# A change to a kernel

A Trainium2 kernel in raw Bass. Each change is traced through the code before it is run; then its result is given, and at the end why.

## The inputs

From the reference program:

~~~python
kernel_name = 'mk_gnn_ffn_d1_gnn_r32_7e50d7'
~~~

The reference program's inputs, by name, type and shape:

~~~text
x: float32 [3125, 256]
src: int32 [50000]
dst: int32 [50000]
L0_gnn_conv_weight: float32 [256, 256]
L0_gnn_conv_bias: float32 [256]
L0_gnn_self_weight: float32 [256, 256]
L0_gnn_bias: float32 [256]
L0_gnn_gamma: float32 [256]
L0_gnn_beta: float32 [256]
L0_ffn_gate_w: float32 [256, 8]
L0_ffn_gate_b: float32 [8]
L0_ffn_w1: float32 [8, 256, 1024]
L0_ffn_b1: float32 [8, 1024]
L0_ffn_w2: float32 [8, 1024, 256]
L0_ffn_b2: float32 [8, 256]
~~~

## The kernel

This version passes the check below. Parts that the changes do not touch are left out, as marked.

~~~python
from contextlib import ExitStack
from math import ceil
import concourse.bass as bass
from concourse import mybir
ALU = mybir.AluOpType
ACT = mybir.ActivationFunctionType
AX_X = mybir.AxisListType.X
F32 = mybir.dt.float32
F32R = mybir.dt.float32r
BF16 = mybir.dt.bfloat16
I32 = mybir.dt.int32
NT = 25
MARGIN = 4
BATCH = 8
DPG = 2
TB = 3
XG = 5
EPS = 1e-5
ROUND = 12582912.0
NOWHERE = 1.0e6
FLT_MAX = 3.4028234663852886e38
CAPACITY_FACTOR = 1.25
INFINITE = 1.0e4
LG = 4
T_BANKS = (5, 6, 7)
TURN = 3
E_BANKS = (4, 1)
L_BANKS = (2, 3)
def gnn_then_moe(nc, x, src, dst, conv_w, conv_b, self_w, self_b, gamma, beta,
                 gate_w, gate_b, w1, b1, w2, b2, out):
    N, D = x.shape
    E = src.shape[0]
    NX, _, F = w1.shape
    NP = N // NT
    NCH = E // NP
    CPT = NCH // NT
    WIN = CPT + 2 * MARGIN
    RING = 2 * CPT
    NB = WIN // BATCH
    KD = D // 128
    KF = F // 128
    CAP = max(1, ceil(CAPACITY_FACTOR * N / NX))
    SLOTS = 512
    SP4 = ceil(CAP / 4)
    SC = 4 * SP4
    TOK, PRB, RES = D, D + 1, D + 4
    ROW = RES + D
    GRP = 100
    NG = NCH // GRP
    HALVES = ((0, KD * F), (KD * F, KD * F + KF * D))
    BN_POOL = (1, 2, 3)
    ROUTES = ((0, 3 * LG), (3 * LG, NT))
    NQ = ceil(NT / LG)
    TX = NT // XG
    DC = NCH // (XG * DPG)
    NDEG = XG * DPG
    def owner(t):
        if t // TX == XG - 1:
            return "dve"
        return "pool" if t // TX >= 1 and t % TX >= 2 else "act"
    def h2_count(who, tiles):
        return sum(owner(t) == who for t in range(tiles))
    assert NT * NP == N and NCH * NP == E and CPT * NT == NCH and SC <= SLOTS
    assert WIN % BATCH == 0 and MARGIN * 2 == BATCH and NT % 2 == 1 and NX % 2 == 0
    table = nc.dram_tensor("message_table", (N, D), F32).ap()
    slots = nc.dram_tensor("dispatched_rows", (NX * SLOTS, ROW), F32).ap()
    with ExitStack() as ctx:
        def sb(name, shape, dt=F32):
            return ctx.enter_context(nc.sbuf_tensor(name, shape, dt))
        def sem(name):
            return ctx.enter_context(nc.semaphore(name))
        FB = 4
        part_a, part_b, part_c, part_d = 52 * 1024, NT * D * FB, RING * D * FB, 12 * 1024
        part_e = 2 * (KD * F + KF * D) * FB
        part_f = (KD * F + KF * D) * FB
        arena_at = ceil(nc.sbuf_base / 32) * 32
        sb("arena", [128, (part_a + part_b + part_c + part_d + part_e + part_f) // FB])
        class Part:
            def __init__(self, start, size):
                self.at, self.end = arena_at + start, arena_at + start + size
            def place(self, name, shape, dt=F32):
                size = 2 if dt == BF16 else 4
                for n in shape[1:]:
                    size *= n
                t = nc.alloc_sbuf_tensor_at(name, shape, dt, offset=self.at)
                self.at += ceil(size / 32) * 32
                assert self.at <= self.end, name
                return t
        starts = [0, part_a, part_a + part_b, part_a + part_b + part_c, part_a + part_b + part_c + part_d,
                  part_a + part_b + part_c + part_d + part_e]
        def part(n):
            return Part(starts[n], (part_a, part_b, part_c, part_d, part_e, part_f)[n])
        XY = part(0).place("XY", [NP, NT, ROW])
        Y = XY[:, :, 0:D]
        X = XY[:, :, RES:ROW]
        Z = part(1).place("Z", [NP, NT, D])
        G = part(2).place("G", [NP, RING, D])
        OH = part(3).place("OH", [NP, WIN, NP])
# ... lines 99 to 109 left out
        p = part(2)
        lgT = p.place("lgT", [NX, 2, LG * NP])
        t8a = p.place("t8a", [NP, NT, NX])
        t8b = p.place("t8b", [NP, NT, NX])
        raw = part(5).place("raw", [128, KD * F + KF * D])
        w_hi, w_lo = [], []
# ... lines 116 to 122 left out
        R = p.place("R", [SP4, 2, 4, D])
# ... lines 124 to 132 left out
        def w1_of(a):
            return a[:, 0:KD * F].rearrange("p (k f) -> p k f", k=KD)
        def w2_of(a):
            return a[:, KD * F:].rearrange("p (k d) -> p k d", k=KF)
        empty = sb("empty", [SP4, 1, ROW])
        ident = sb("ident", [128, 128])
# ... lines 139 to 163 left out
        std = sb("std", [NP, NT])
        rstd = sb("rstd", [NP, NT])
        nmr = sb("nmr", [NP, NT])
        rstd1 = sb("rstd1", [NP, NT])
        sqdeg = sb("sqdeg", [NT, NP])
# ... lines 169 to 175 left out
        bnr = sb("bnr", [NP, 4, D])
        lg = sb("lg", [NP, NT, NX])
        pick = sb("pick", [NP, NT, NX], BF16)
        v25 = sb("v25", [NP, 5, NT])
        slot_i = sb("slot_i", [NP, NT], I32)
        tok_i = sb("tok_i", [SP4, 2, 4], I32)
        PS = ctx.enter_context(nc.psum_tensor("PS", [128, 8, 512], F32))
# ... lines 183 to 215 left out
        out_init = sem("out_init")
        var2_ready, std2_ready, nmr_ready, h2_turned, h2T_ready = (
            sem(s) for s in ("var2_ready", "std2_ready", "nmr_ready", "h2_turned", "h2T_ready"))
        h2_ready = {who: sem(f"h2_ready_{who}") for who in ("act", "pool", "dve")}
        logits_done, logits_copied, logits_turned = (
            sem(s) for s in ("logits_done", "logits_copied", "logits_turned"))
        shifted, exped, picked, counted, slots_ready, probs_ready, scattered = (
            sem(s) for s in ("shifted", "exped", "picked", "counted", "slots_ready", "probs_ready", "scattered"))
        raw_ld = [sem(f"raw_ld{half}") for half in range(2)]
        w_hi_ready, w_lo_ready = sem("w_hi_ready"), sem("w_lo_ready")
# ... lines 226 to 232 left out
        NCONST = 10
        block = ctx.enter_context(nc.Block())
        def one(n):
            return bass.ds(n, 1)
        def hold(eng, s, n):
            eng.wait_ge(s, n)
            eng.sem_inc(passed, 1)
        def past(n):
            return n + 1
        def free(g, k):
            return TX * g + max(0, k - 1)
        @block.sync
        def _(sp):
            def edge_list(a):
                return a.rearrange("(k p j) -> p k j", k=NG, j=NP)
            sp.dma_start(erow[:, 0], edge_list(dst)).then_inc(dst_ld, 16)
            xt = x.rearrange("(t p) d -> p t d", p=NP)
# ... lines 250 to 253 left out
            def weights(e, first=False):
                sources = (w1[one(e)].rearrange("a (k p) f -> p (a k) f", p=128),
                           w2[one(e)].rearrange("a (k p) d -> p (a k) d", p=128))
                for half, (place, source) in enumerate(zip((w1_of(raw), w2_of(raw)), sources)):
                    if not first:
                        sp.wait_ge(w_hi_ready, 2 * e - 1 + half)
                        sp.wait_ge(w_lo_ready, 2 * e - 1 + half)
                    sp.dma_start(place, source).then_inc(raw_ld[half], 16)
            def load_rows(e, b):
                sp.dma_start(R[:, b], slots[bass.ds(e * SLOTS, SC), 0:D]
                             .rearrange("(p j) c -> p j c", j=4)).then_inc(r_ld[b], 16)
            def load_tail(e, b):
                sp.dma_start(tail[:, b], slots[bass.ds(e * SLOTS, SC), D:ROW]
                             .rearrange("(p j) c -> p j c", j=4)).then_inc(tail_ld[b], 16)
            weights(0, True)
            sp.wait_ge(consts, NCONST)
            for e in range(NX):
                sp.dma_start(slots[e * SLOTS:e * SLOTS + SC, :].rearrange("(p j) c -> p j c", j=4),
                             empty[:].to_broadcast([SP4, 4, ROW])).then_inc(empties_stored, 16)
            tt = table.rearrange("(t p) d -> p t d", p=NP)
            for g in range(XG):
# ... lines 275 to 287 left out
            sp.wait_ge(out_init, 16 * XG)
            sp.dma_start(b2row[:], b2.rearrange("(a e) d -> a e d", a=1).to_broadcast([SP4, NX, D])).then_inc(b2_ld, 16)
            def inputs(e, b):
                sp.wait_ge(r_turned, e - 1)
                load_rows(e, b)
                weights(e)
            def tokens(e, i, b):
                sp.wait_ge(y_ready, e - 1)
                load_tail(e, b)
                sp.wait_ge(placed[b], 64 * i)
                sp.sem_inc(yb_free, 1)
# ... lines 299 to 310 left out
        def _(pool):
# ... lines 312 to 344 left out
            pool.tensor_tensor(Y[:, a:z, :], Y[:, a:z, :],
                               dinv[:, a:z].unsqueeze(2).to_broadcast([NP, TX, D]), ALU.mult).then_inc(y_scaled[4], 1)
            pool.wait_ge(table_stored, 16 * XG)
            def gather_half(half, i):
# ... lines 349 to 385 left out
            for n, g in enumerate(BN_POOL):
                piece = Z[:, g * TX:(g + 1) * TX, :]
                pool.tensor_tensor(piece, piece, bnr[:, 2].unsqueeze(1).to_broadcast([NP, TX, D]),
                                   ALU.mult).then_inc(pool_step, 1)
                pool.wait_ge(pool_step, 4 + n)
                pool.tensor_tensor(piece, piece, bnr[:, 3].unsqueeze(1).to_broadcast([NP, TX, D]),
                                   ALU.add).then_inc(bn_part, 1)
            for t in range(NT):
                if owner(t) == "pool":
                    pool.wait_ge(nmr_ready, 2 + t // TX + 1)
                    pool.tensor_scalar(Y[:, t, :], X[:, t, :], rstd[:, t:t + 1], nmr[:, t:t + 1],
                                       ALU.mult, ALU.add).then_inc(h2_ready["pool"], 1)
            for n, (t0, t1) in enumerate(ROUTES):
                pool.wait_ge(slots_ready, n + 1)
                pool.wait_ge(probs_ready, n + 1)
                for who in h2_ready:
                    if h2_count(who, t1) > 0:
                        pool.wait_ge(h2_ready[who], h2_count(who, t1))
                for t in range(t0, t1):
                    if t == 0:
                        pool.wait_ge(empties_stored, 16 * NX)
                    pool.indirect_dma_start(
                        out=slots, out_offset=bass.IndirectOffsetOnAxis(ap=slot_i[:, t:t + 1], axis=0),
                        in_=XY[:, t, :], in_offset=None,
                        bounds_check=NX * SLOTS - 1, oob_is_err=False).then_inc(scattered, 16)
            pool.wait_ge(scattered, 16 * NT)
            pool.wait_ge(out_init, 16 * XG)
            def low_parts(e, b):
                for half, (a, z) in enumerate(HALVES):
                    hold(pool, w_hi_ready, 2 * e + half + 1)
                    pool.tensor_tensor(w_lo[b][:, a:z], raw[:, a:z], w_hi[b][:, a:z].bitcast(F32),
                                       ALU.subtract).then_inc(w_lo_ready, 1)
            def place_rows(e, b):
                hold(pool, y_ready, e + 1)
                for j in range(4):
                    pool.indirect_dma_start(
                        out=out, out_offset=bass.IndirectOffsetOnAxis(ap=tok_i[:, b, j:j + 1], axis=0),
                        in_=yb[:, b, j, :], in_offset=None,
                        bounds_check=N - 1, oob_is_err=False).then_inc(placed[b], 16)
# ... lines 425 to 432 left out
        def _(act):
# ... lines 434 to 436 left out
            for c, v in enumerate((conv_b, self_b, gamma, beta)):
                act.dma_start(rows[:, c], v.rearrange("(a d) -> a d", a=1).to_broadcast([NP, D])).then_inc(rows_ld, 16)
            act.dma_start(wg[:], gate_w.rearrange("(k p) e -> p k e", p=128)).then_inc(gate_ld, 16)
            act.dma_start(gb[:], gate_b.rearrange("(e a) -> e a", a=1)).then_inc(gate_ld, 16)
# ... lines 441 to 448 left out
            def copy_hT(g, k):
                act.wait_ge(h_turned, past(TX * g + k + 1))
                act.wait_ge(xw_done, past(free(g, k)))
                act.activation(hT[:, k % 2], PS[:, 3 + k % 2, 0:KD * NP].rearrange("p (k n) -> p k n", k=KD),
                               ACT.Copy).then_inc(hT_ready, 1)
            def copy_xw(g, k):
                act.wait_ge(xw_done, past(TX * g + k + 1))
                act.activation(Y[:, one(TX * g + k), :].rearrange("p a d -> p (a d)"), PS[0:NP, 5 + k % 2, 0:D],
                               ACT.Copy).then_inc(xw_copied, 1)
# ... lines 458 to 463 left out
            def layernorm(g, first, k):
                act.wait_ge(h_turned, past(TX * (g - 1) + k + 1))
                t = one(first + k)
                act.activation(h5[:, k], X[:, t, :].rearrange("p a d -> p (a d)"), ACT.Identity, bias=nmr[:, t],
                               scale=rstd[:, t]).then_inc(h_ready, 1)
            act.wait_ge(nmr_ready, 1)
            for k in range(TX):
                layernorm(XG, 0, k)
# ... lines 472 to 481 left out
            def stage(i, half, first=False):
                if not first:
                    for s in range(half * CPT, (half + 1) * CPT):
                        act.wait_ge(gathered[s], 16 * i)
                act.activation(idx[:, half * CPT:(half + 1) * CPT],
                               srcT[:, bass.ds(RING * i + half * CPT, CPT)], ACT.Copy).then_inc(idx_staged, 1)
            stage(0, 0, True)
            stage(0, 1, True)
            def copy_self(g, first, k):
                act.wait_ge(xw_done, past(TX * g + k + 1))
                act.activation(Z[:, one(first + k), :].rearrange("p a d -> p (a d)"), PS[0:NP, 5 + k % 2, 0:D],
                               ACT.Copy).then_inc(xw_copied, 1)
            def second_lap(g, first, last=False):
                for k in range(TX):
                    copy_hT(g, k)
                    if k >= 1:
                        copy_self(g, first, k - 1)
                    if not last:
                        layernorm(g + 1, first + TX, k)
                copy_self(g, first, TX - 1)
            with act.Fori(XG, 2 * XG - 1) as g:
                second_lap(g, TX * (g - XG))
            second_lap(2 * XG - 1, NT - TX, last=True)
            def high_parts(e, b):
                for half, (a, z) in enumerate(HALVES):
                    act.wait_ge(raw_ld[half], 16 * (e + 1))
                    act.activation(w_hi[b][:, a:z], raw[:, a:z], ACT.Copy).then_inc(w_hi_ready, 1)
            def square(t, b, done):
                act.wait_ge(dev_ready, t + 1)
                act.activation(dev[:, b, 1], dev[:, b, 0], ACT.Square).then_inc(done, 1)
            def two_squares(i):
                stage(i, 0)
                square(2 * i - 2, 0, squared)
                stage(i, 1)
                square(2 * i - 1, 1, squared)
            two_squares(1)
            act.wait_ge(missed, 1)
            high_parts(0, 0)
            with act.Fori(2, NT // 2) as i:
                two_squares(i)
            stage(NT // 2, 0)
            square(NT - 3, 0, squared)
            square(NT - 2, 1, squared)
            square(NT - 1, 0, squared)
            act.wait_ge(flag_ready, 1)
            late = act.value_load(flag[0:1, 0:1], min_val=0, max_val=E)
            with act.If(late > 0):
                with act.Fori(0, NT) as t:
                    act.wait_ge(fx_dev, t + 1)
                    act.activation(dev[:, 0, 1], dev[:, 0, 0], ACT.Square).then_inc(fx_squared, 1)
            act.wait_ge(bn_scale, 1)
            act.activation(bnr[:, 1], bnr[:, 0], ACT.Sqrt, bias=eps[0:NP, 0:1]).then_inc(bnstd, 1)
            act.wait_ge(gate_ld, 32)
            def copy_h2T(t):
                act.wait_ge(h2_turned, t + 1)
                if t >= TB:
                    act.wait_ge(logits_done, t - TB + 1)
                act.activation(hT[:, t % TB], PS[:, T_BANKS[t % TB], 0:KD * NP].rearrange("p (k n) -> p k n", k=KD),
                               ACT.Copy).then_inc(h2T_ready, 1)
            def copy_logits(q):
                n = min(LG, NT - LG * q)
                act.wait_ge(logits_done, LG * q + n)
                if q >= 2:
                    act.wait_ge(logits_turned, q - 1)
                act.activation(lgT[:, q % 2, 0:n * NP], PS[0:NX, E_BANKS[q % 2], 0:n * NP], ACT.Identity,
                               bias=gb[:]).then_inc(logits_copied, 1)
            def copy_tile(t):
                copy_h2T(t)
                if t % LG == AFTER - 1 and t >= LG:
                    copy_logits(t // LG - 1)
            AFTER = 2
            for g in range(XG):
                act.wait_ge(var2_ready, g + 1)
                act.activation(std[:, g * TX:(g + 1) * TX], mv[:, g * TX:(g + 1) * TX, 1], ACT.Sqrt,
                               bias=eps[0:NP, 0:1]).then_inc(std2_ready, 1)
                if g >= 1:
                    for t in range((g - 1) * TX, g * TX):
                        copy_tile(t)
                if g < XG - 1:
                    act.wait_ge(nmr_ready, 2 + g + 1)
                for t in range(g * TX, (g + 1) * TX):
                    if owner(t) == "act":
                        act.activation(Y[:, t, :], X[:, t, :], ACT.Identity, bias=nmr[:, t:t + 1],
                                       scale=rstd[:, t:t + 1]).then_inc(h2_ready["act"], 1)
            def exp_part(n):
                t0, t1 = ROUTES[n]
                act.wait_ge(shifted, n + 1)
                act.activation(t8b[:, t0:t1], t8a[:, t0:t1], ACT.Exp).then_inc(exped, 1)
            for t in range((XG - 1) * TX, NT):
                copy_tile(t)
                if t == NT - 1 - TURN:
                    exp_part(0)
            for q in range(NQ - 2, NQ):
                copy_logits(q)
            exp_part(1)
            act.wait_ge(b1_ready, 1)
            def high_rows(e):
                act.wait_ge(r_turned, e + 1)
                act.activation(buf_hi[:], PS[:, 0:KD, 0:SC], ACT.Copy).then_inc(buf_hi_ready, 1)
            def hidden(e):
                for f in range(KF):
                    act.wait_ge(hid_done, KF * e + f + 1)
                    act.wait_ge(hid_lo_ready, past(KF * e + f - 1) if f >= 2 else past(KF * e))
                    act.activation(hid[:, f % 2], PS[:, 2 + f % 2, 0:SC], ACT.Relu,
                                   bias=b1c[:, one(KF * e + f)]).then_inc(hid_relu, 1)
                    act.wait_ge(hid_relu, KF * e + f + 1)
                    act.wait_ge(ffn_done, past(e))
                    act.activation(hid_hi[:, f], hid[:, f % 2], ACT.Copy).then_inc(hid_hi_ready, 1)
            high_rows(0)
            act.wait_ge(scattered, 16 * NT)
            act.wait_ge(out_init, 16 * XG)
            hidden(0)
            high_parts(1, 1)
            high_rows(1)
            with act.Fori(1, NX // 2) as i:
                for b in range(2):
                    hidden(2 * i - 1 + b)
                    high_rows(2 * i + b)
                    high_parts(2 * i + b, b)
            hidden(NX - 1)
        @block.tensor
        def _(pe):
            for s in (h_turned, xw_done, ffn_done):
                pe.sem_inc(s, 1)
            pe.sem_inc(deg_counted, DPG)
            pe.wait_ge(ident_ready, 1)
            idn = ident[0:NP, 0:NP]
            def turn_edges(which):
                pe.wait_ge(erow_conv, which + 1)
                for k in range(NG):
                    mm = pe.transpose(PS[0:NP, which, k * GRP:(k + 1) * GRP], erow_f[:, which, k],
                                      ident[0:GRP, 0:GRP])
                mm.then_inc(erow_turned, 1)
            turn_edges(0)
            def turn_h(g, k):
                pe.wait_ge(h_ready, TX * g + k + 1)
                pe.wait_ge(hT_ready, past(free(g, k)))
                for c in range(KD):
                    mm = pe.transpose(PS[:, 3 + k % 2, c * NP:(c + 1) * NP], h5[:, k, c * 128:(c + 1) * 128], idn)
                mm.then_inc(h_turned, 1)
            def times_w(g, k, which):
                pe.wait_ge(hT_ready, past(TX * g + k + 1))
                pe.wait_ge(xw_copied, past(free(g, k)))
                for c in range(KD):
                    mm = pe.matmul(PS[0:NP, 5 + k % 2, 0:D], hT[:, k % 2, c], wcs[:, c, which * D:(which + 1) * D],
                                   start=(c == 0), stop=(c == KD - 1))
                mm.then_inc(xw_done, 1)
            def count(g, b):
                pe.wait_ge(onehot_deg, DPG * g + b + 1)
                for k in range(DC):
                    mm = pe.matmul(PS[0:NT, 2, 0:NP], onq[:, b, :, k], onr[:, b, :, k],
                                   start=False, stop=False, skip_group_check=True)
                mm.then_inc(deg_counted, 1)
# ... lines 635 to 672 left out
            def sum_dev(t, b, ready, stop=False):
                pe.wait_ge(ready, t + 1)
                for c in range(2):
                    mm = pe.matmul(PS[0:NP, 2 + c, 0:D], ones[:], dev[:, b, c], start=False, stop=stop,
                                   skip_group_check=True)
                return mm
            def zero_sums():
                for c in range(2):
                    pe.matmul(PS[0:NP, 2 + c, 0:D], nought[:], rows[:, 0], start=True, stop=False,
                              skip_group_check=True)
# ... lines 683 to 688 left out
            def two_tiles(i):
                aggregate(2 * i, 0, -MARGIN, 0, WIN, i)
                sum_dev(2 * i - 2, 0, squared).then_inc(dev_summed, 1)
                aggregate(2 * i + 1, 1, half, 0, WIN, i)
                sum_dev(2 * i - 1, 1, squared).then_inc(dev_summed, 1)
            two_tiles(1)
            pe.wait_ge(missed, 1)
            pe.matmul(PS[0:1, 7, 0:1], ones[:, 0:1], missing[:], start=True, stop=True).then_inc(missed_sum, 1)
            with pe.Fori(2, NT // 2) as i:
                two_tiles(i)
            aggregate(NT - 1, 0, -MARGIN, 0, CPT + MARGIN, NT // 2)
            sum_dev(NT - 3, 0, squared).then_inc(dev_summed, 1)
            sum_dev(NT - 2, 1, squared).then_inc(dev_summed, 1)
            sum_dev(NT - 1, 0, squared, stop=True).then_inc(dev_summed, 1)
            pe.wait_ge(flag_ready, 1)
            late = pe.value_load(flag[0:1, 0:1], min_val=0, max_val=E)
            with pe.If(late > 0):
                with pe.Fori(0, NCH) as c:
                    with pe.Fori(0, NT) as t:
                        pe.wait_ge(fx_gathered, 16 * (c + 1))
                        pe.wait_ge(fx_onehot, NT * c + t + 1)
                        pe.matmul(PS[0:NP, 4, 0:D], OH[:, 0], G[:, 0, :], start=True, stop=True).then_inc(fx_mm, 1)
                zero_sums()
                with pe.Fori(0, NT) as t:
                    sum_dev(t, 0, fx_squared).then_inc(fx_summed, 1)
            pe.wait_ge(gate_ld, 32)
            def turn_h2(t):
                pe.wait_ge(h2_ready[owner(t)], h2_count(owner(t), t + 1))
                if t >= TB:
                    pe.wait_ge(h2T_ready, t - TB + 1)
                for k in range(KD):
                    mm = pe.transpose(PS[:, T_BANKS[t % TB], k * NP:(k + 1) * NP], Y[:, t, k * 128:(k + 1) * 128], idn)
                mm.then_inc(h2_turned, 1)
            def logits(t):
                q, n = t // LG, t % LG
                pe.wait_ge(h2T_ready, t + 1)
                if n == 0 and q >= 2:
                    pe.wait_ge(logits_copied, q - 1)
                for k in range(KD):
                    mm = pe.matmul(PS[0:NX, E_BANKS[q % 2], n * NP:(n + 1) * NP], wg[:, k], hT[:, t % TB, k],
                                   start=(k == 0), stop=(k == KD - 1))
                mm.then_inc(logits_done, 1)
            def turn_logits(q):
                pe.wait_ge(logits_copied, q + 1)
                for t in range(LG * q, min(NT, LG * (q + 1))):
                    mm = pe.transpose(PS[0:NP, L_BANKS[t >= ROUTES[1][0]], t * NX:(t + 1) * NX],
                                      lgT[:, q % 2, (t % LG) * NP:(t % LG + 1) * NP], ident[0:NX, 0:NX])
                mm.then_inc(logits_turned, 1)
            def count_tokens(n):
                t0, t1 = ROUTES[n]
                pe.wait_ge(picked, n + 1)
                counts = PS[0:NP, 0, 0:NT * NX].rearrange("p (t e) -> p t e", e=NX)
                pe.matmul(counts[:, t0:t1], upper[:], pick[:, t0:t1], start=True, stop=False, skip_group_check=True)
                for t in range(t1 - 1):
                    a = max(t + 1, t0)
                    mm = pe.matmul(counts[:, a:t1], ones_bf[:], pick[:, t].unsqueeze(1).to_broadcast([NP, t1 - a, NX]),
                                   start=False, stop=(t == t1 - 2), skip_group_check=True)
                mm.then_inc(counted, 1)
            for t in range(NT):
                turn_h2(t)
                if t >= TB - 1:
                    done = t - TB + 1
                    logits(done)
                    if done % LG == 2 and done >= LG:
                        turn_logits(done // LG - 1)
                if t == NT - 1 - TURN:
                    count_tokens(0)
            for t in range(NT - TB + 1, NT):
                logits(t)
            for q in range(NQ - 2, NQ):
                turn_logits(q)
            count_tokens(1)
            def turn_rows(e, i, b):
                pe.wait_ge(r_ld[b], 16 * (i + 1))
                for j in range(4):
                    for k in range(KD):
                        mm = pe.transpose(PS[:, k, j * SP4:(j + 1) * SP4], R[:, b, j, k * 128:(k + 1) * 128],
                                          ident[0:SP4, 0:SP4])
                mm.then_inc(r_turned, 1)
            def hidden(e, b):
                pe.wait_ge(buf_hi_ready, e + 1)
                pe.wait_ge(buf_lo_ready, e + 1)
                pe.wait_ge(w_hi_ready, 2 * e + 1)
                pe.wait_ge(w_lo_ready, 2 * e + 1)
                h, l = w1_of(w_hi[b]), w1_of(w_lo[b])
                for f in range(KF):
                    cols = slice(f * 128, (f + 1) * 128)
                    if f >= 2:
                        pe.wait_ge(hid_relu, KF * e + f - 1)
                    for k in range(KD):
                        pe.matmul(PS[:, 2 + f % 2, 0:SC], h[:, k, cols], buf_hi[:, k], start=(k == 0), stop=False)
                        pe.matmul(PS[:, 2 + f % 2, 0:SC], h[:, k, cols], buf_lo[:, k], start=False, stop=False)
                        mm = pe.matmul(PS[:, 2 + f % 2, 0:SC], l[:, k, cols], buf_hi[:, k],
                                       start=False, stop=(k == KD - 1))
                    mm.then_inc(hid_done, 1)
            def results(e, b):
                pe.wait_ge(w_hi_ready, 2 * e + 2)
                pe.wait_ge(w_lo_ready, 2 * e + 2)
                pe.wait_ge(y_copied, past(4 * e))
                h, l = w2_of(w_hi[b]), w2_of(w_lo[b])
                for f in range(KF):
                    pe.wait_ge(hid_lo_ready, past(KF * e + f + 1))
                    for j in range(4):
                        cols = slice(j * SP4, (j + 1) * SP4)
                        o = PS[0:SP4, 4 + j, 0:D]
                        pe.matmul(o, hid_hi[:, f, cols], h[:, f], start=(f == 0), stop=False)
                        pe.matmul(o, hid_hi[:, f, cols], l[:, f], start=False, stop=False)
                        mm = pe.matmul(o, hid_lo[:, f, cols], h[:, f], start=False, stop=(f == KF - 1))
                mm.then_inc(ffn_done, 1)
            turn_rows(0, 0, 0)
            hidden(0, 0)
            turn_rows(1, 0, 1)
            results(0, 0)
            with pe.Fori(1, NX // 2) as i:
                hidden(2 * i - 1, 1)
                turn_rows(2 * i, i, 0)
                results(2 * i - 1, 1)
                hidden(2 * i, 0)
                turn_rows(2 * i + 1, i, 1)
                results(2 * i, 0)
            hidden(NX - 1, 1)
            results(NX - 1, 1)
        @block.vector
        def _(dve):
            done = [0]
            def link(ins):
                done[0] += 1
                ins.then_inc(dve_step, 1)
                dve.wait_ge(dve_step, done[0])
            def flat(a):
                return a.rearrange("p a d -> p (a d)")
            for s in (y_copied, hid_lo_ready):
                dve.sem_inc(s, 1)
# ... lines 822 to 824 left out
            def layer_stats(g, ready):
                for t in range(g * TX, (g + 1) * TX):
                    ins = dve.bn_stats(stats[:, t], X[:, t, :])
                link(ins)
                for t in range(g * TX, (g + 1) * TX):
                    ins = dve.bn_aggr(mv[:, t], stats[:, t])
                ins.then_inc(ready, 1)
            def layer_rstd(g, root):
                dve.wait_ge(root, g + 1)
                return dve.reciprocal(rstd[:, g * TX:(g + 1) * TX], std[:, g * TX:(g + 1) * TX])
            for g in range(XG):
                dve.wait_ge(x_ld[g], 16)
                layer_stats(g, var_ready)
                if g == 0:
                    dve.wait_ge(erow_turned, 1)
                    link(dve.tensor_copy(dstT[:], PS[0:NP, 0, 0:NCH]))
                    link(dve.tensor_scalar(qf[:], dstT[:], 1.0 / NP, 0.5 / NP - 0.5, ALU.mult, ALU.add))
                    link(dve.tensor_scalar(rf[:], qf[:], ROUND, None, ALU.add))
                    link(dve.tensor_scalar(qf[:], rf[:], ROUND, None, ALU.subtract))
                    dve.tensor_copy(q_bf[:], qf[:])
                    link(dve.scalar_tensor_tensor(out=r_bf[:], in0=qf[:], scalar=-float(NP), in1=dstT[:],
                                                  op0=ALU.mult, op1=ALU.add))
                if g == 1:
                    dve.wait_ge(src_ld, 16)
# ... lines 849 to 853 left out
            dve.wait_ge(rstd_ready, NT)
            dve.scalar_tensor_tensor(out=nmr[:], in0=mv[:, :, 0], scalar=-1.0, in1=rstd[:], op0=ALU.mult,
                                     op1=ALU.mult).then_inc(nmr_ready, 1)
            dve.tensor_scalar(rstd1[:], rstd[:], 1.0, None, ALU.add).then_inc(nmr_ready, 1)
            def layernorm(g, first):
                dve.wait_ge(h_turned, past(TX * g))
                for k in range(TX):
                    dve.tensor_scalar(h5[:, k], flat(X[:, one(first + k), :]), mv[:, one(first + k), 0],
                                      rstd[:, one(first + k)], ALU.subtract, ALU.mult).then_inc(h_ready, 1)
            with dve.Fori(0, XG) as g:
                layernorm(g, TX * g)
                for b in range(DPG):
                    dve.wait_ge(deg_counted, DPG * g + b + 1)
                    c = bass.ds(DC * (DPG * g + b), DC)
                    dve.tensor_tensor(onq[:, b], q_bf[:, c].unsqueeze(1).to_broadcast([NP, NT, DC]), lanes[:, 0:NT],
                                      ALU.is_equal)
                    dve.tensor_tensor(onr[:, b], r_bf[:, c].unsqueeze(1).to_broadcast([NP, NP, DC]), lanes[:],
                                      ALU.is_equal).then_inc(onehot_deg, 1)
            dve.wait_ge(degsqrt_turned, 1)
            dve.reciprocal(dinv[:], PS[0:NP, 0, 0:NT]).then_inc(dinv_ready, 1)
            dve.wait_ge(dinv_ready, 1)
            dve.wait_ge(xw_copied, past(NT))
            for g in range(2):
                a, z = g * TX, (g + 1) * TX
                dve.tensor_tensor(Y[:, a:z, :], Y[:, a:z, :], dinv[:, a:z].unsqueeze(2).to_broadcast([NP, TX, D]),
                                  ALU.mult).then_inc(y_scaled[g], 1)
            def onehot_tile(t, par, skip, end, first=False):
                n = end - skip
                dve.tensor_scalar(dloc[:, par, skip:end], dstT[:, bass.ds(CPT * t - MARGIN + skip, n)],
                                  tile0[:, one(t)], None, ALU.subtract).then_inc(dloc_ready, 1)
                dve.wait_ge(dloc_ready, t + 1)
                for b in range(NB):
                    if not first:
                        dve.wait_ge(batch_done, NB * (t - 1) + b + 1)
                    for k in range(max(skip, b * BATCH), min(end, (b + 1) * BATCH)):
                        ins = dve.tensor_scalar(OH[:, k], lane[:], dloc[:, par, k:k + 1], None, ALU.is_equal)
                    ins.then_inc(onehots, 1)
            onehot_tile(0, 0, MARGIN, WIN, first=True)
            dve.wait_ge(nmr_ready, 2)
            dve.wait_ge(rows_ld, 64)
            link(dve.tensor_tensor(bnr[:, 0], rows[:, 0], rows[:, 1], ALU.add))
            with dve.Fori(XG, 2 * XG) as g:
                first = TX * (g - XG)
                dve.wait_ge(h_ready, TX * (g + 1))
                for k in range(TX):
                    t = one(first + k)
                    ins = dve.tensor_scalar(flat(X[:, t, :]), flat(X[:, t, :]), rstd1[:, t], nmr[:, t],
                                            ALU.mult, ALU.add)
                ins.then_inc(xh_ready, 1)
                dve.wait_ge(xw_copied, past(TX * (g + 1)))
                piece = Z[:, bass.ds(first, TX), :]
                dve.tensor_tensor(piece, piece, bnr[:, 0].unsqueeze(1).to_broadcast([NP, TX, D]), ALU.add) \
                   .then_inc(z_biased, 1)
            for g in range(XG):
                dve.wait_ge(y_scaled[g], TX if g in (2, 3) else 1)
            dve.wait_ge(z_biased, XG)
            def own_messages(t):
                dve.scalar_tensor_tensor(out=flat(Z[:, one(t), :]), in0=flat(Y[:, one(t), :]), scalar=dinv[:, one(t)],
                                         in1=flat(Z[:, one(t), :]), op0=ALU.mult, op1=ALU.add).then_inc(own_added, 1)
            def finish_tile(t, par):
                dve.wait_ge(own_added, t + 1)
                dve.wait_ge(batch_done, NB * (t + 1))
                dve.scalar_tensor_tensor(out=flat(Z[:, one(t), :]), in0=PS[0:NP, par, 0:D], scalar=dinv[:, one(t)],
                                         in1=flat(Z[:, one(t), :]), op0=ALU.mult, op1=ALU.add).then_inc(z_done, 1)
            def deviate(t, b, first=False):
                if not first:
                    dve.wait_ge(dev_summed, t - 1)
                dve.tensor_tensor(dev[:, b, 0], flat(Z[:, one(t), :]), shift[:], ALU.subtract).then_inc(dev_ready, 1)
            dve.memset(nought[:], 0.0)
            link(dve.memset(XY[:, :, D:RES], 0.0))
            link(dve.tensor_copy(XY[:, :, TOK], tokid[:]))
            own_messages(0)
            onehot_tile(1, 1, 0, WIN)
# ... lines 927 to 940 left out
            link(dve.tensor_tensor(qf[:], dstT[:], hi[:], ALU.is_ge))
            link(dve.tensor_tensor(rf[:], rf[:], qf[:], ALU.add))
            dve.reduce_sum(missing[:], rf[:], axis=AX_X).then_inc(missed, 1)
            link(dve.scalar_tensor_tensor(out=qf[:], in0=dstT[:], scalar=1.0, in1=rf[:], op0=ALU.add, op1=ALU.mult))
            link(dve.tensor_scalar(qf[:], qf[:], -1.0, None, ALU.add))
            dve.wait_ge(missed_sum, 1)
            dve.tensor_copy(flag[:], PS[0:1, 7, 0:1]).then_inc(flag_ready, 1)
# ... lines 948 to 964 left out
            deviate(NT - 2, 1)
            finish_tile(NT - 1, 0)
            dve.wait_ge(z_done, NT)
            deviate(NT - 1, 0)
            late = dve.value_load(flag[0:1, 0:1], min_val=0, max_val=E)
            with dve.If(late > 0):
                with dve.Fori(0, NCH) as c:
                    dve.tensor_scalar(fx_loc[:], tile0[:], -1.0, qf[:, one(c)], ALU.mult, ALU.add) \
                       .then_inc(fx_located, 1)
                    dve.tensor_copy(fx_idx[:], srcT[:, one(c)]).then_inc(fx_staged, 1)
                    with dve.Fori(0, NT) as t:
                        dve.wait_ge(fx_located, c + 1)
                        dve.tensor_scalar(OH[:, 0], lane[:], fx_loc[:, one(t)], None, ALU.is_equal) \
                           .then_inc(fx_onehot, 1)
                        dve.wait_ge(fx_mm, NT * c + t + 1)
                        dve.scalar_tensor_tensor(out=flat(Z[:, one(t), :]), in0=PS[0:NP, 4, 0:D],
                                                 scalar=dinv[:, one(t)], in1=flat(Z[:, one(t), :]),
                                                 op0=ALU.mult, op1=ALU.add).then_inc(fx_added, 1)
                        dve.wait_ge(fx_added, NT * c + t + 1)
                dve.wait_ge(dev_summed, NT)
                with dve.Fori(0, NT) as t:
                    dve.tensor_tensor(dev[:, 0, 0], flat(Z[:, one(t), :]), shift[:], ALU.subtract).then_inc(fx_dev, 1)
                    hold(dve, fx_summed, t + 1)
            dve.wait_ge(dev_summed, NT)
            link(dve.tensor_scalar(bnr[:, 3], PS[0:NP, 2, 0:D], 1.0 / N, None, ALU.mult))
            dve.tensor_tensor(shift[:], shift[:], bnr[:, 3], ALU.add)
            link(dve.tensor_tensor(bnr[:, 2], bnr[:, 3], bnr[:, 3], ALU.mult))
            dve.scalar_tensor_tensor(out=bnr[:, 0], in0=PS[0:NP, 3, 0:D], scalar=1.0 / N, in1=bnr[:, 2],
                                     op0=ALU.mult, op1=ALU.subtract).then_inc(bn_scale, 1)
            dve.wait_ge(bnstd, 1)
            link(dve.reciprocal(bnr[:, 2], bnr[:, 1]))
            link(dve.tensor_tensor(bnr[:, 2], bnr[:, 2], rows[:, 2], ALU.mult))
            link(dve.tensor_tensor(bnr[:, 3], shift[:], bnr[:, 2], ALU.mult))
            dve.tensor_tensor(bnr[:, 3], rows[:, 3], bnr[:, 3], ALU.subtract).then_inc(bn_rows, 1)
            dve.wait_ge(bn_rows, 1)
            def layer_norms(g):
                link(layer_rstd(g, std2_ready))
                a, z = g * TX, (g + 1) * TX
                dve.scalar_tensor_tensor(out=nmr[:, a:z], in0=mv[:, a:z, 0], scalar=-1.0, in1=rstd[:, a:z],
                                         op0=ALU.mult, op1=ALU.mult).then_inc(nmr_ready, 1)
            def scale_and_shift(g):
                piece = Z[:, g * TX:(g + 1) * TX, :]
                link(dve.tensor_tensor(piece, piece, bnr[:, 2].unsqueeze(1).to_broadcast([NP, TX, D]), ALU.mult))
                link(dve.tensor_tensor(piece, piece, bnr[:, 3].unsqueeze(1).to_broadcast([NP, TX, D]), ALU.add))
            scale_and_shift(0)
            for g in range(XG):
                a, z = g * TX, (g + 1) * TX
                if g in BN_POOL:
                    dve.wait_ge(bn_part, g - BN_POOL[0] + 1)
                dve.scalar_tensor_tensor(out=X[:, a:z, :], in0=Z[:, a:z, :], scalar=0.0, in1=X[:, a:z, :],
                                         op0=ALU.max, op1=ALU.add).then_inc(x2_ready, 1)
                dve.wait_ge(x2_ready, g + 1)
                layer_stats(g, var2_ready)
                if g >= 1:
                    layer_norms(g - 1)
                if g == 1:
                    scale_and_shift(XG - 1)
            layer_norms(XG - 1)
            dve.wait_ge(nmr_ready, 2 + XG)
            for t in range(NT):
                if owner(t) == "dve":
                    dve.tensor_scalar(Y[:, t, :], X[:, t, :], rstd[:, t:t + 1], nmr[:, t:t + 1],
                                      ALU.mult, ALU.add).then_inc(h2_ready["dve"], 1)
            counts = PS[0:NP, 0, 0:NT * NX].rearrange("p (t e) -> p t e", e=NX)
            def route(n):
                t0, t1 = ROUTES[n]
                nt = t1 - t0
                best, total, chosen, place, lost = (v25[:, c, t0:t1] for c in range(5))
                def wide(a):
                    return a.unsqueeze(2).to_broadcast([NP, nt, NX])
                logit = PS[0:NP, L_BANKS[n], 0:NT * NX].rearrange("p (t e) -> p t e", e=NX)[:, t0:t1]
                work, picks = lg[:, t0:t1], pick[:, t0:t1]
                dve.wait_ge(logits_turned, ceil(t1 / LG))
                link(dve.tensor_reduce(best, logit, AX_X, ALU.max))
                dve.tensor_tensor(t8a[:, t0:t1], logit, wide(best), ALU.subtract).then_inc(shifted, 1)
                link(dve.tensor_tensor(work, logit, wide(best), ALU.is_equal))
                link(dve.tensor_tensor(work, work, rank[:, t0:t1], ALU.mult))
                link(dve.tensor_reduce(chosen, work, AX_X, ALU.max))
                dve.tensor_tensor(picks, work, wide(chosen), ALU.is_equal).then_inc(picked, 1)
                dve.wait_ge(picked, n + 1)
                dve.wait_ge(counted, n + 1)
                link(dve.tensor_tensor(work, counts[:, t0:t1], picks, ALU.mult))
                link(dve.tensor_reduce(place, work, AX_X, ALU.add))
                dve.tensor_scalar(lost, place, float(CAP), NOWHERE, ALU.is_gt, ALU.mult)
                link(dve.scalar_tensor_tensor(out=place, in0=chosen, scalar=-float(SLOTS), in1=place,
                                              op0=ALU.mult, op1=ALU.add))
                dve.scalar_tensor_tensor(out=slot_i[:, t0:t1], in0=place, scalar=float(NX * SLOTS - 1), in1=lost,
                                         op0=ALU.add, op1=ALU.add).then_inc(slots_ready, 1)
            def probabilities(n):
                t0, t1 = ROUTES[n]
                dve.wait_ge(exped, n + 1)
                link(dve.tensor_reduce(v25[:, 1, t0:t1], t8b[:, t0:t1], AX_X, ALU.add))
                dve.reciprocal(XY[:, t0:t1, PRB], v25[:, 1, t0:t1]).then_inc(probs_ready, 1)
            for n in range(len(ROUTES)):
                route(n)
                probabilities(n)
            def low_rows(e):
                dve.wait_ge(buf_hi_ready, e + 1)
                dve.tensor_tensor(buf_lo[:], PS[:, 0:KD, 0:SC], buf_hi[:].bitcast(F32),
                                  ALU.subtract).then_inc(buf_lo_ready, 1)
            def low_hidden(e):
                for f in range(KF):
                    dve.wait_ge(hid_hi_ready, KF * e + f + 1)
                    dve.tensor_tensor(hid_lo[:, f], hid[:, f % 2], hid_hi[:, f].bitcast(F32),
                                      ALU.subtract).then_inc(hid_lo_ready, 1)
            base, LINKS = done[0], 7
            def take_results(e, b):
                dve.wait_ge(ffn_done, past(e + 1))
                dve.wait_ge(yb_free, e + 1)
                for j in range(4):
                    dve.tensor_tensor(yb[:, b, j], PS[0:SP4, 4 + j, 0:D], flat(b2row[:, one(e), :]),
                                      ALU.add).then_inc(y_copied, 1)
            def finish(e, i, b):
                n = 0
                def then(ins):
                    nonlocal n
                    n += 1
                    ins.then_inc(dve_step, 1)
                    hold(dve, dve_step, LINKS * e + (base + n))
                hold(dve, tail_ld[b], 16 * (i + 1))
                dve.tensor_copy(tok_i[:, b], tail[:, b, :, TOK - D])
                dve.wait_ge(y_copied, past(4 * e + 4))
                for j in range(4):
                    ins = dve.tensor_scalar(yb[:, b, j], yb[:, b, j], tail[:, b, j, PRB - D:PRB - D + 1], None,
                                            ALU.mult)
                then(ins)
                y = yb[:, b].rearrange("p j d -> p (j d)")
                then(dve.tensor_scalar(fin_a[:], y, FLT_MAX, None, ALU.is_le))
                then(dve.scalar_tensor_tensor(out=fin_b[:], in0=y, scalar=-FLT_MAX, in1=fin_a[:],
                                              op0=ALU.is_ge, op1=ALU.subtract))
                then(dve.tensor_scalar(fin_b[:], fin_b[:], INFINITE, None, ALU.mult))
                then(dve.scalar_tensor_tensor(out=fin_a[:].bitcast(I32), in0=y, scalar=-FLT_MAX, in1=fin_a[:],
                                              op0=ALU.is_ge, op1=ALU.mult))
                then(dve.copy_predicated(fin_b[:], fin_a[:].bitcast(I32), y))
                then(dve.tensor_tensor(yb[:, b], fin_b[:].rearrange("p (j d) -> p j d", j=4),
                                       tail[:, b, :, RES - D:ROW - D], ALU.add))
                dve.sem_inc(y_ready, 1)
                assert n == LINKS
            low_rows(0)
            low_hidden(0)
            low_rows(1)
            dve.wait_ge(b2_ld, 16)
            with dve.Fori(1, NX // 2) as i:
                take_results(2 * i - 2, 0)
                low_hidden(2 * i - 1)
                low_rows(2 * i)
                finish(2 * i - 2, i - 1, 0)
                take_results(2 * i - 1, 1)
                low_hidden(2 * i)
                low_rows(2 * i + 1)
                finish(2 * i - 1, i - 1, 1)
            take_results(NX - 2, 0)
            low_hidden(NX - 1)
# ... lines 1118 to 1120 left out
INPUTS = ["x", "src", "dst", "L0_gnn_conv_weight", "L0_gnn_conv_bias", "L0_gnn_self_weight", "L0_gnn_bias",
          "L0_gnn_gamma", "L0_gnn_beta", "L0_ffn_gate_w", "L0_ffn_gate_b", "L0_ffn_w1", "L0_ffn_b1",
          "L0_ffn_w2", "L0_ffn_b2"]
def kernel(**inputs):
# ... lines 1125 to 1129 left out
    for name in INPUTS:
        a = np.ascontiguousarray(inputs[name])
        arrays[f"in_{name}"] = a
        args.append(nc.dram_tensor(f"in_{name}", a.shape, mybir.dt.from_np(a.dtype), kind="ExternalInput").ap())
    shape = arrays["in_x"].shape
    args.append(nc.dram_tensor("out", shape, F32, kind="ExternalOutput").ap())
    gnn_then_moe(nc, *args)
    r = run_bass_kernel_spmd(nc, [arrays], core_ids=[0])
    return r.results[0]["out"]
~~~

## The check

Each version is built for the chip and then run in the instruction-level simulator with its race detector on. The run must end, and the outputs must be finite and agree with the reference within bounds. A version can fail by a data race, a semaphore race, a deadlock, NaN or inf, wrong values, a read of memory that it has not written, or a refusal by the build. The simulator fills memory that was never written with NaN and refuses most reads of bytes that still belong to an earlier tile.

## Change 1, to the kernel above

~~~diff
--- before.py
+++ after.py
@@ -23,7 +23,7 @@
 INFINITE = 1.0e4
 LG = 4
 T_BANKS = (5, 6, 7)
-TURN = 3
+TURN = 4
 E_BANKS = (4, 1)
 L_BANKS = (2, 3)
 def gnn_then_moe(nc, x, src, dst, conv_w, conv_b, self_w, self_b, gamma, beta,
@@ -549,7 +549,7 @@
                 copy_h2T(t)
                 if t % LG == AFTER - 1 and t >= LG:
                     copy_logits(t // LG - 1)
-            AFTER = 2
+            AFTER = 1
             for g in range(XG):
                 act.wait_ge(var2_ready, g + 1)
                 act.activation(std[:, g * TX:(g + 1) * TX], mv[:, g * TX:(g + 1) * TX, 1], ACT.Sqrt,
@@ -1019,19 +1019,12 @@
                     layer_norms(g - 1)
                 if g == 1:
                     scale_and_shift(XG - 1)
-            layer_norms(XG - 1)
-            dve.wait_ge(nmr_ready, 2 + XG)
-            for t in range(NT):
-                if owner(t) == "dve":
-                    dve.tensor_scalar(Y[:, t, :], X[:, t, :], rstd[:, t:t + 1], nmr[:, t:t + 1],
-                                      ALU.mult, ALU.add).then_inc(h2_ready["dve"], 1)
             counts = PS[0:NP, 0, 0:NT * NX].rearrange("p (t e) -> p t e", e=NX)
-            def route(n):
+            def choose(n):
                 t0, t1 = ROUTES[n]
-                nt = t1 - t0
-                best, total, chosen, place, lost = (v25[:, c, t0:t1] for c in range(5))
+                best, chosen = v25[:, 0, t0:t1], v25[:, 1, t0:t1]
                 def wide(a):
-                    return a.unsqueeze(2).to_broadcast([NP, nt, NX])
+                    return a.unsqueeze(2).to_broadcast([NP, t1 - t0, NX])
                 logit = PS[0:NP, L_BANKS[n], 0:NT * NX].rearrange("p (t e) -> p t e", e=NX)[:, t0:t1]
                 work, picks = lg[:, t0:t1], pick[:, t0:t1]
                 dve.wait_ge(logits_turned, ceil(t1 / LG))
@@ -1041,6 +1034,10 @@
                 link(dve.tensor_tensor(work, work, rank[:, t0:t1], ALU.mult))
                 link(dve.tensor_reduce(chosen, work, AX_X, ALU.max))
                 dve.tensor_tensor(picks, work, wide(chosen), ALU.is_equal).then_inc(picked, 1)
+            def place(n):
+                t0, t1 = ROUTES[n]
+                chosen, place, lost = (v25[:, c, t0:t1] for c in range(1, 4))
+                work, picks = lg[:, t0:t1], pick[:, t0:t1]
                 dve.wait_ge(picked, n + 1)
                 dve.wait_ge(counted, n + 1)
                 link(dve.tensor_tensor(work, counts[:, t0:t1], picks, ALU.mult))
@@ -1053,11 +1050,20 @@
             def probabilities(n):
                 t0, t1 = ROUTES[n]
                 dve.wait_ge(exped, n + 1)
-                link(dve.tensor_reduce(v25[:, 1, t0:t1], t8b[:, t0:t1], AX_X, ALU.add))
-                dve.reciprocal(XY[:, t0:t1, PRB], v25[:, 1, t0:t1]).then_inc(probs_ready, 1)
-            for n in range(len(ROUTES)):
-                route(n)
-                probabilities(n)
+                link(dve.tensor_reduce(v25[:, 4, t0:t1], t8b[:, t0:t1], AX_X, ALU.add))
+                dve.reciprocal(XY[:, t0:t1, PRB], v25[:, 4, t0:t1]).then_inc(probs_ready, 1)
+            choose(0)
+            layer_norms(XG - 1)
+            dve.wait_ge(nmr_ready, 2 + XG)
+            for t in range(NT):
+                if owner(t) == "dve":
+                    dve.tensor_scalar(Y[:, t, :], X[:, t, :], rstd[:, t:t + 1], nmr[:, t:t + 1],
+                                      ALU.mult, ALU.add).then_inc(h2_ready["dve"], 1)
+            place(0)
+            probabilities(0)
+            choose(1)
+            place(1)
+            probabilities(1)
             def low_rows(e):
                 dve.wait_ge(buf_hi_ready, e + 1)
                 dve.tensor_tensor(buf_lo[:], PS[:, 0:KD, 0:SC], buf_hi[:].bitcast(F32),
~~~

### Trace

1. The hunks in order.
 - `TURN = 3` becomes 4. It moves `count_tokens(0)` on the tensor queue (PSUM bank 0, `picked`, `counted`) and `exp_part(0)` on the scalar queue (`shifted`, `exped`, `t8a`, `t8b`).
 - `AFTER = 2` becomes 1. It moves the in-loop `copy_logits` calls on the scalar queue (`lgT`, banks 4 and 1, `logits_done`, `logits_turned`, `logits_copied`).
 - `layer_norms(XG - 1)` and the vector-owned h2 tiles leave their old place (`nmr`, `nmr_ready`, `Y`, `h2_ready["dve"]`).
 - `route` is split into `choose` and `place` (`v25` columns 0 to 3, `lg`, `pick`, banks 2, 3, 0).
 - `probabilities` uses `v25[:, 4]` in place of column 1.
 - The calls become choose(0), layer norm of group 4, the h2 tiles of group 4, place(0), probabilities(0), choose(1), place(1), probabilities(1).

2. Sizes: NT = 25, XG = 5, so TX = 5; LG = 4, NQ = 7, TB = 3; ROUTES = (0,12), (12,25). `owner`: tiles 0 to 6 are "act"; 7, 8, 9 "pool"; 10, 11 "act"; 12 to 14 "pool"; 15, 16 "act"; 17 to 19 "pool"; 20 to 24 "dve".

3. TURN. The new trip is t = 20 on both queues. Tensor at t = 20: `turn_h2(20)`, `logits(18)`, `turn_logits(3)` since 18 % 4 == 2, then `count_tokens(0)` waiting `picked` 1. Can `picked` arrive while the vector queue owes tile 20? choose(0) now precedes the group 4 tiles and those precede place(0), so `picked` 1 is produced before `counted` is asked for. TURN adds no cycle of its own.

4. choose(0) before `layer_norms(4)`. It waits `logits_turned` ceil(12/4) = 3, that is `turn_logits(2)`, issued when done = 14, at tensor trip t = 16. Tile 16 is "act" and needs `nmr_ready` 2+3+1 = 6. `layer_norms(3)` runs in the vector loop at g = 4, before choose(0), and gives that sixth increment. `std` for group 4 needs `var2_ready` 5, also issued before. So hoisting choose(0) asks for nothing that the vector queue still holds back.

5. The `v25` columns. choose writes 0 (best) and 1 (chosen); place reads 1 and writes 2 and 3; probabilities writes 4. `chosen` now lives across the group 4 tiles, and column 1 is no longer overwritten by the sum. The two routes use separate tile ranges. The read of column 1 in place follows the link after `tensor_reduce(chosen, ...)`. The local name `place` inside `def place` shadows only within that body. The number of `link` calls is unchanged, and `base` is taken after them, so the later waits on `dve_step` still count right.

6. AFTER, by hand. The scalar line is `if t % LG == AFTER - 1 and t >= LG: copy_logits(t // LG - 1)`. With AFTER = 1 it fires at t = 4, 8, 12, 16, 20, 24 for q = 0, 1, 2, 3, 4, 5. The first call is inside `copy_tile(4)`, after `copy_h2T(4)`.

7. Is the wait in that first call satisfiable? `copy_logits(0)` has n = 4 and runs `act.wait_ge(logits_done, LG * q + n)`, so it needs `logits_done` 4. The increments come from `mm.then_inc(logits_done, 1)` in `logits(t)`, so `logits(3)` must finish. `logits_done` is not among the semaphores that the printed start of the tensor block raises by hand (`h_turned`, `xw_done`, `ffn_done`, `deg_counted`).

8. The tensor loop issues `logits(done)` with done = t - 2, after `turn_h2(t)` of the same trip. Trips: t = 2 gives logits(0), t = 3 logits(1), t = 4 logits(2), t = 5 logits(3). So `logits(3)` sits behind `turn_h2(5)`.

9. `turn_h2(5)` waits `h2_ready[owner(5)]` at `h2_count(owner(5), 6)`. owner(5): 5 // 5 = 1, 5 % 5 = 0, not >= 2, so "act", and the count over tiles 0 to 5 is 6. The scalar engine must have produced h2 of tile 5.

10. Where is tile 5 produced? In the scalar loop at g = 0, five activations for tiles 0 to 4 bring `h2_ready["act"]` to 5. At g = 1 the order is: wait `var2_ready` 2, Sqrt, then `for t in range((g - 1) * TX, g * TX): copy_tile(t)` for t = 0 to 4, then wait `nmr_ready` 4, then the activations for tiles 5 and 6. So tile 5 comes after `copy_tile(4)` in the scalar program.

11. Closing the ring. The scalar queue stands in `copy_tile(4)` at `logits_done` 4, with value 3. The tensor queue stands in `turn_h2(5)` at `h2_ready["act"]` 6, with value 5. Each increment lies behind the other wait. The Trainium skill describes the ScalarE queue as strict FIFO, so the tile 5 activation cannot overtake the wait; TensorE pulls only weight loads ahead and starts matmuls in program order, so `logits(3)` cannot overtake the transposes of tile 5 either.

12. Does the earlier value agree? With AFTER = 2 the first call is in `copy_tile(5)`, at g = 2, after the activations of tiles 5 and 6 at g = 1. Then `turn_h2(5)` passes, so the passing code does not meet the ring. No other engine increments `h2_ready["act"]` or `logits_done` in the printed lines. The vector queue would carry on to choose(0) and stand there at `logits_turned` 3; Pool would stand at its scatter waits.

13. The remaining place, t = 24. It calls `copy_logits(5)`, and `for q in range(NQ - 2, NQ)` calls it again for q = 5 before q = 6. `logits_copied` would reach 7 before `lgT` for q = 6 is written, while `turn_logits(6)` waits for 7, and the second write of `lgT[:, 1]` could meet the reads by `turn_logits(5)`. That would be a race late in the routing, but execution never gets past tile 4.

14. Weighing. The regrouping of the vector work, the columns and TURN close. The AFTER change gives a scalar/tensor ring certain on every schedule at tile 5, ahead of the possible race at the duplicated q = 5. The forecast is a hang, with scalar and tensor waiting for each other.

Verdict before the run: it deadlocks (chance of passing: 2 in 100).

### Result

The version deadlocked.

~~~text
DeadlockException: Deadlock detected!
simulate(): machine quiescent with 27 timeline(s) still parked — deadlock:
  core 0 I-127: parked on SemWait { wait: SyncWait { sync_type: semaphore, id: 205, ant_name: Some("x2_ready"), wait_mode: sem_ge_imm, wait_value: Some(5), wait_reg: None }, receive_overhead_ns: 0 }
  core 0 I-1329: parked on SemWait { wait: SyncWait { sync_type: semaphore, id: 215, ant_name: Some("logits_done"), wait_mode: sem_ge_imm, wait_value: Some(4), wait_reg: None }, receive_overhead_ns: 8 }
  core 0 I-2494: parked on SemWait { wait: SyncWait { sync_type: semaphore, id: 212, ant_name: Some("h2_ready_act"), wait_mode: sem_ge_imm, wait_value: Some(6), wait_reg: None }, receive_overhead_ns: 12 }
  core 0 I-4383: parked on SemWait { wait: SyncWait { sync_type: semaphore, id: 208, ant_name: Some("std2_ready"), wait_mode: sem_ge_imm, wait_value: Some(3), wait_reg: None }, receive_overhead_ns: 7 }
[cut]
~~~

## Trying a fix

Steps 6 to 11 found it: `logits_done` 4 is the scalar wait, `h2_ready_act` 6 the tensor wait. Against step 12, `std2_ready` 3 holds the vector queue in `layer_norms(2)`. The message is cut. `AFTER = 2` breaks this ring and also removes step 13's duplicate.

~~~diff
--- before.py
+++ after.py
@@ -550,5 +550,5 @@
                 if t % LG == AFTER - 1 and t >= LG:
                     copy_logits(t // LG - 1)
-            AFTER = 1
+            AFTER = 2
             for g in range(XG):
                 act.wait_ge(var2_ready, g + 1)
~~~

The calls now fall at tiles 5, 9, 13, 17 and 21 for q = 0 to 4, leaving 5 and 6 to the last loop. The remaining risk is the regrouped vector work: choose(0) needs `turn_logits(2)` at trip 16, whose inputs precede it. `place(0)` needs `counted` 1 at trip 20, after tile 20 and `picked` 1 are supplied. Both orders close; left-out lines leave a small doubt. Chance of passing: 93 in 100.

The patched version passed the check.

The pass bears out the ring: with the first copy after the activation of tile 5, `turn_h2(5)` can pass. Tile 6 is not part of the ring. The patched version was not run on a chip. The patch cures the fault, but gives up the whole `AFTER` hunk, including the earlier copies for q = 1 to 4, where the printed lines show no such ring. The regrouped vector work and `TURN = 4` passed together; neither was run alone.

## Why change 1 failed

Each engine's program order, read from the code, decides: a queue cannot issue work that stands behind its own unmet wait. The Trainium skill's PSUM page says that the ScalarE queue is strict FIFO and that matmuls start in order. Before the change, the first `copy_logits` call came after the activations of tiles 5 and 6, so `turn_h2(5)` could pass. A chip would hang as well (not run).

The trace in hindsight. The trace's forecast was right, and steps 6 to 11 decided it.

Step 12 is false twice. "The vector queue would carry on to choose(0)": it stops at g = 3 in `layer_norms(2)`, since the scalar queue has given only two `std2_ready` increments. "Pool would stand at its scatter waits": Pool stops sooner, at tile 12, which needs `nmr_ready` 5 while `layer_norms(1)` left it at 4.

Step 13's second fault, `copy_logits(5)` called twice, was not reached; the patched version lacks it, since `AFTER = 2` gives q = 0 to 4 in the loop and 5 and 6 after it. The results settle the ring, not that race.

To carry over. When a wait on one in-order queue is moved earlier, check whether the producer of its awaited count sits, directly or through other queues, behind a wait for something that the moved wait's own queue issues only after that new place.
